# A change to a kernel

A Trainium2 kernel in Tile for eight cores. Each change is traced through the code before it is run; then its result is given, and at the end why.

## The inputs

From the reference program:

~~~python
kernel_name = 'mk_decoder_postln_d1_seqx_r8_ae8476'
~~~

The reference program's inputs, by name, type and shape, before any split over the cores:

~~~text
x: bfloat16 [16, 56, 128]
ctx_1024: bfloat16 [16, 1500, 128]
mask_1x1xSxS2_ff0: bfloat16 [1, 1, 56, 1500]
L0_attn_Wq: bfloat16 [128, 128]
L0_attn_bq: bfloat16 [128]
L0_attn_Wk: bfloat16 [128, 128]
L0_attn_bk: bfloat16 [128]
L0_attn_Wv: bfloat16 [128, 128]
L0_attn_bv: bfloat16 [128]
L0_attn_Wo: bfloat16 [128, 128]
L0_attn_bo: bfloat16 [128]
L0_attn_slopes: bfloat16 [16]
L0_xattn_Wq: bfloat16 [128, 128]
L0_xattn_bq: bfloat16 [128]
L0_xattn_Wk: bfloat16 [128, 128]
L0_xattn_bk: bfloat16 [128]
L0_xattn_Wv: bfloat16 [128, 128]
L0_xattn_bv: bfloat16 [128]
L0_xattn_Wo: bfloat16 [128, 128]
L0_xattn_bo: bfloat16 [128]
L0_ffn_shared_w1: bfloat16 [512, 128]
L0_ffn_shared_b1: bfloat16 [512]
L0_ffn_shared_w2: bfloat16 [128, 512]
L0_ffn_shared_b2: bfloat16 [128]
L0_ffn_router_w: bfloat16 [8, 128]
L0_ffn_router_b: bfloat16 [8]
L0_ffn_spec_w1: bfloat16 [8, 512, 128]
L0_ffn_spec_b1: bfloat16 [8, 512]
L0_ffn_spec_w2: bfloat16 [8, 128, 512]
L0_ffn_spec_b2: bfloat16 [8, 128]
~~~

## The kernel

This version passes the check below.

~~~python
import math
import ml_dtypes
import numpy as np
import concourse.bass as bass
import concourse.tile as tile
from concourse import mybir
BF = mybir.dt.bfloat16
F32 = mybir.dt.float32
AF = mybir.ActivationFunctionType
ALU = mybir.AluOpType
AX = mybir.AxisListType
NB = 2
Q = 56
TOK = NB * Q
D = 128
KT = 12
KP = 125
SK = 1500
NE = 8
FF = 512
REM = 12
EPS = 1e-5
GROUPS = [list(range(8))]
CORES = ("core_a", "core_b", "hbm")
def input_shard_spec():
    return {
        "x": (CORES, None, None),
        "ctx_1024": (CORES, None, None),
        "L0_ffn_spec_w1": (CORES, None, None),
        "L0_ffn_spec_w2": (CORES, None, None),
    }
def _tables():
    p = np.arange(128)
    own = ((p[:, None] % 64) // 8 == np.arange(8)[None, :]).astype(np.float32)
    kpos = np.zeros((128, 64), np.float32)
    lim = np.zeros((128, 2), np.float32)
    for base in (0, 64):
        kpos[base, :Q] = np.arange(Q) - (Q - 1)
        kpos[base + 1, :Q] = np.arange(Q)
        lim[base, 1] = 3e38
        lim[base + 1, 0] = -3e38
    m4 = ((p[:, None] % 32) // 8 == np.arange(4)[None, :]).astype(np.float32)
    bt = np.concatenate([np.eye(128, dtype=np.float32), own, kpos, lim, m4], axis=1)
    return bt.astype(ml_dtypes.bfloat16)
def kernel(tc, ins, outs):
    nc = tc.nc
    PE, DVE, ACT, POOL, SP = nc.tensor, nc.vector, nc.scalar, nc.gpsimd, nc.sync
    ins = {k: v[tuple(slice(None) for _ in v.shape)] for k, v in ins.items()}
    out = outs[0][:, :, :]
    bt_np = _tables()
    bt_d = nc.inline_tensor(bt_np, name="bt_tab")
    NBT = bt_np.shape[1]
    with (
        tc.sbuf_pool(name="cst", bufs=1) as cst,
        tc.sbuf_pool(name="wrk", bufs=1) as wrk,
        tc.sbuf_pool(name="prob", bufs=3) as prob,
        tc.manual_schedule(),
    ):
        psA_cm = tc.psum_pool(name="psA", bufs=8)
        psA = psA_cm.__enter__()
        def bank(name, dtype=F32):
            return psA.tile([128, 512] if dtype == F32 else [128, 1024], dtype, name=name, tag="a", bufs=8)
        bt = cst.tile([128, NBT], BF, name="bt")
        x_sb = cst.tile([TOK, D], BF, name="x_sb")
        w1 = [cst.tile([128, D], BF, name=f"w1_{i}") for i in range(4)]
        w2 = [cst.tile([128, D], BF, name=f"w2_{i}") for i in range(4)]
        ctxT = [cst.tile([128, SK], BF, name=f"ctxT{b}") for b in range(NB)]
        ctxr = cst.tile([NB * REM, D], BF, name="ctxr")
        bcol = [cst.tile([128, 1], BF, name=f"bcol{i}") for i in range(6)]
        sl = cst.tile([128, 8], BF, name="sl")
        msk = cst.tile([Q, SK], BF, name="msk")
        rtw = cst.tile([NE, D], BF, name="rtw")
        shw1 = cst.tile([128, 4, D], BF, name="shw1")
        shw2 = cst.tile([128, FF], BF, name="shw2")
        spw1 = cst.tile([128, 4, D], BF, name="spw1")
        spw2 = cst.tile([128, FF], BF, name="spw2")
        zrow = cst.tile([128, 3, D], BF, name="zrow")
        b2m = cst.tile([128, D], BF, name="b2m")
        b1r = cst.tile([128, D], BF, name="b1r")
        ones = cst.tile([128, 32], BF, name="ones")
        one0 = cst.tile([128, TOK], BF, name="one0")
        epsc = cst.tile([128, 1], F32, name="epsc")
        mhalf = cst.tile([128, 1], F32, name="mhalf")
        xT = wrk.tile([128, NB, 64], BF, name="xT")
        v1 = wrk.tile([128, 16, NB, 9], BF, name="v1")
        combp = wrk.tile([128, 128], BF, name="combp")
        SP.dma_start(out=x_sb[:], in_=ins["x"].rearrange("b q d -> (b q) d"))
        ACT.dma_start(out=bt[:], in_=bt_d[:, :])
        SP.dma_start(out=w1[0][:], in_=ins["L0_attn_Wq"])
        ACT.dma_start(out=w1[1][:], in_=ins["L0_attn_Wk"])
        SP.dma_start_transpose(out=ctxT[0][:, :SK - REM], in_=ins["ctx_1024"][0, :SK - REM])
        ACT.dma_start(out=w1[2][:], in_=ins["L0_attn_Wv"])
        ACT.dma_start(out=w2[1][:], in_=ins["L0_xattn_Wk"])
        ACT.preload_act_table_set("natural_log_exp_and_others")
        ACT.dma_start(out=w1[3][:], in_=ins["L0_attn_Wo"])
        ACT.dma_start(out=w2[2][:], in_=ins["L0_xattn_Wv"])
        SP.dma_start(out=ctxr[:], in_=ins["ctx_1024"][:, SK - REM:])
        SP.dma_start(out=w2[0][:], in_=ins["L0_xattn_Wq"])
        SP.dma_start(out=spw1[:], in_=ins["L0_ffn_spec_w1"][0].rearrange("(c p) d -> p c d", c=4))
        SP.dma_start(out=spw2[:], in_=ins["L0_ffn_spec_w2"][0])
        SP.dma_start(out=msk[:], in_=ins["mask_1x1xSxS2_ff0"][0, 0])
        SP.dma_start_transpose(out=ctxT[1][:, :SK - REM], in_=ins["ctx_1024"][1, :SK - REM])
        SP.dma_start(out=shw1[:], in_=ins["L0_ffn_shared_w1"].rearrange("(c p) d -> p c d", c=4))
        SP.dma_start(out=shw2[:], in_=ins["L0_ffn_shared_w2"])
        SP.dma_start(out=w2[3][:], in_=ins["L0_xattn_Wo"])
        for r in range(2):
            POOL.dma_start(out=sl[64 * r:64 * r + 64, :],
                           in_=ins["L0_attn_slopes"][8 * r:8 * r + 8].unsqueeze(0).to_broadcast([64, 8]))
        for i, n in enumerate(["L0_attn_bq", "L0_attn_bk", "L0_attn_bv", "L0_xattn_bk", "L0_xattn_bq", "L0_xattn_bv"]):
            POOL.dma_start(out=bcol[i][:], in_=ins[n].unsqueeze(1))
        DVE.memset(xT[:], 0.0)
        DVE.memset(v1[:], 0.0)
        for b in range(NB):
            DVE.memset(v1[64 * b:64 * b + Q, :, b, 8:9], 1.0)
        DVE.memset(epsc[:], EPS)
        DVE.memset(one0[:], 0.0)
        DVE.memset(one0[0:1, :], 1.0)
        DVE.memset(zrow[:], 0.0)
        DVE.memset(b1r[:], 0.0)
        DVE.memset(b2m[:], 0.0)
        DVE.memset(combp[:], 0.0)
        DVE.memset(combp[:, 8:9], 1.0)
        DVE.memset(ones[:], 1.0)
        DVE.memset(mhalf[:], -0.5)
        for i, n in enumerate(["L0_attn_bo", "L0_xattn_bo"]):
            POOL.dma_start(out=zrow[0:1, i], in_=ins[n].unsqueeze(0))
        POOL.dma_start(out=b2m[0:8], in_=ins["L0_ffn_spec_b2"])
        POOL.dma_start(out=b2m[8:9], in_=ins["L0_ffn_shared_b2"].unsqueeze(0))
        POOL.dma_start(out=zrow[0:1, 2, :NE], in_=ins["L0_ffn_router_b"].unsqueeze(0))
        POOL.dma_start(out=rtw[:], in_=ins["L0_ffn_router_w"])
        POOL.dma_start(out=b1r[0:4], in_=ins["L0_ffn_shared_b1"].rearrange("(c p) -> c p", c=4))
        POOL.dma_start(out=b1r[4:36], in_=ins["L0_ffn_spec_b1"].rearrange("e (c p) -> (e c) p", c=4))
        o = 0
        ident = bt[:, o:o + 128]; o += 128
        own8 = bt[:, o:o + 8]; o += 8
        kpos = bt[:, o:o + 64]; o += 64
        lim = bt[:, o:o + 2]; o += 2
        m4 = bt[:, o:o + 4]; o += 4
        def ln_stats(r, name):
            st = wrk.tile([TOK, 6], F32, name=name + "_st")
            mv = wrk.tile([TOK, 2], F32, name=name + "_mv")
            DVE.bn_stats(out=st[:], in_=r)
            DVE.bn_aggr(out=mv[:], in_=st[:])
            return mv
        def rstd_act(mv, name):
            rs = wrk.tile([TOK, 1], F32, name=name + "_rs")
            lv = wrk.tile([TOK, 1], F32, name=name + "_lv")
            ACT.activation(out=lv[:], in_=mv[:, 1:2], func=AF.Ln, bias=epsc[:TOK, 0:1])
            ACT.activation(out=rs[:], in_=lv[:], func=AF.Exp, scale=-0.5)
            return rs
        def rstd_pool(mv, name):
            rs = wrk.tile([TOK, 1], F32, name=name + "_rs")
            ve = wrk.tile([TOK, 1], F32, name=name + "_ve")
            DVE.tensor_scalar(out=ve[:], in0=mv[:, 1:2], scalar1=EPS, scalar2=None, op0=ALU.add)
            POOL.tensor_tensor(out=rs[:], in0=ve[:], in1=mhalf[:TOK], op=ALU.pow)
            return rs
        def normalise(mv, rs, r, o):
            DVE.tensor_scalar(out=o, in0=r, scalar1=mv[:, 0:1], scalar2=rs[:, 0:1], op0=ALU.subtract, op1=ALU.mult)
        def w_T(w, name, evict):
            pt = bank(name + "_p", BF)
            PE.transpose(pt[:, :D], w[:], ident)
            t = cst.tile([128, D], BF, name=name)
            evict(t[:], pt[:, :D])
            return t[:]
        def by_dve(o, i):
            DVE.tensor_copy(out=o, in_=i)
        def by_act(o, i):
            ACT.activation(out=o, in_=i, func=AF.Copy)
        def q_scale(qps, bias, name):
            qs = wrk.tile([128, TOK], BF, name=name + "_s")
            DVE.tensor_scalar(out=qs[:], in0=qps, scalar1=bias, scalar2=1.0 / math.sqrt(8.0), op0=ALU.add, op1=ALU.mult)
            return qs
        def q_block(qs, b, name):
            t = wrk.tile([128, 8, Q], BF, name=f"{name}_{b}")
            DVE.tensor_tensor(out=t[:], in0=qs[:, Q * b:Q * b + Q].unsqueeze(1).to_broadcast([128, 8, Q]),
                              in1=own[:], op=ALU.mult)
            return t
        own = cst.tile([128, 8, Q], BF, name="own")
        DVE.tensor_copy(out=own[:], in_=own8.unsqueeze(2).to_broadcast([128, 8, Q]))
        px = bank("px", BF)
        PE.transpose(px[:, :TOK], x_sb[:], ident[:TOK, :TOK])
        DVE.tensor_copy(out=xT[:, :, :Q], in_=px[:, :TOK].rearrange("p (b q) -> p b q", b=NB))
        wqT = w_T(w1[0], "wqT", by_dve)
        wkT = w_T(w1[1], "wkT", by_act)
        pq = bank("pq")
        PE.matmul(pq[:, :128], wqT, xT[:].rearrange("p b q -> p (b q)"), start=True, stop=True)
        pk = bank("pk")
        PE.matmul(pk[:, :128], wkT, xT[:].rearrange("p b q -> p (b q)"), start=True, stop=True)
        wvT = w_T(w1[2], "wvT", by_act)
        kT = wrk.tile([128, NB, 64], BF, name="kT")
        qs1 = wrk.tile([128, NB, Q], BF, name="qs1")
        DVE.tensor_scalar(out=qs1[:], in0=pq[:, :128].rearrange("p (b q) -> p b q", b=NB)[:, :, :Q], scalar1=bcol[0][:, 0:1],
                          scalar2=1.0 / math.sqrt(8.0), op0=ALU.add, op1=ALU.mult)
        ACT.activation(out=kT[:].rearrange("p b q -> p (b q)"), in_=pk[:, :128], func=AF.Identity, bias=bcol[1][:, 0:1])
        qs1f = qs1[:].rearrange("p b q -> p (b q)")
        qb1 = [q_block(qs1f, b, "qb1") for b in range(NB)]
        pv = bank("pv")
        PE.matmul(pv[:, :D], xT[:].rearrange("p b q -> p (b q)"), wvT, start=True, stop=True)
        slc = cst.tile([128, 8], BF, name="slc")
        DVE.tensor_scalar(out=slc[:], in0=sl[:], scalar1=lim[:, 0:1], scalar2=lim[:, 1:2], op0=ALU.max, op1=ALU.min)
        slr = cst.tile([128, 8, Q], BF, name="slr")
        ACT.activation(out=slr[:], in_=slc[:].unsqueeze(2).to_broadcast([128, 8, Q]), func=AF.Copy)
        s1 = [bank(f"s1_{r}") for r in range(2)]
        for b in range(NB):
            for r in range(2):
                PE.matmul(s1[r][64 * b:64 * b + 64, :448], kT[64 * r:64 * r + 64, b],
                          qb1[b][64 * r:64 * r + 64].rearrange("p h q -> p (h q)"), start=True, stop=False)
        for r in range(2):
            for b in range(NB):
                PE.matmul(s1[r][64 * b:64 * b + 64, :448], kpos[64 * r:64 * r + 64, :],
                          slr[64 * r:64 * r + 64].rearrange("p h q -> p (h q)"), start=False, stop=True)
        for b in range(NB):
            (by_act if b else by_dve)(v1[64 * b:64 * b + Q, :, b, 0:8], pv[64 * b:64 * b + Q, :D].rearrange("p (h d) -> p h d", d=8))
        p1 = wrk.tile([128, 2, 8, Q], BF, name="p1")
        for r in range(2):
            ACT.activation(out=p1[:, r].rearrange("p h q -> p (h q)"), in_=s1[r][:, :448], func=AF.Exp)
        wk2T = w_T(w2[1], "wk2T", by_dve)
        woT = w_T(w1[3], "woT", by_dve)
        prx = bank("prx", BF)
        PE.transpose(prx[:, :NB * REM], ctxr[:], ident[:NB * REM, :NB * REM])
        for b in range(NB):
            DVE.tensor_copy(out=ctxT[b][:, SK - REM:], in_=prx[:, REM * b:REM * b + REM])
        k2 = [cst.tile([128, SK], BF, name=f"k2_{b}") for b in range(NB)]
        v2 = [cst.tile([KP, KT, D], BF, name=f"v2_{b}") for b in range(NB)]
        def keys(b, h, evict):
            t = bank(f"pk2_{b}{h}")
            PE.matmul(t[:, :500], wk2T, ctxT[b][:, 500 * h:500 * h + 500], start=True, stop=True)
            if evict == "act":
                ACT.activation(out=k2[b][:, 500 * h:500 * h + 500], in_=t[:, :500], func=AF.Identity, bias=bcol[3][:, 0:1])
            else:
                DVE.tensor_scalar(out=k2[b][:, 500 * h:500 * h + 500], in0=t[:, :500], scalar1=bcol[3][:, 0:1],
                                  scalar2=None, op0=ALU.add)
        def values_in(b, h, t):
            for i in range(4):
                k = 4 * h + i
                PE.matmul(t[:KP, 128 * i:128 * i + 128], ctxT[b][:, KP * k:KP * k + KP], wv2T, start=True, stop=True)
            DVE.tensor_copy(out=v2[b][:, 4 * h:4 * h + 4].rearrange("p t d -> p (t d)"), in_=t[:KP, :])
        keys(0, 0, "dve")
        pn = bank("pn")
        for r in range(2):
            for h in range(8):
                e = 8 * r + h
                PE.matmul(pn[:Q, 18 * e:18 * e + 18], p1[:, r, h], v1[:, e].rearrange("p b n -> p (b n)"), start=True, stop=True)
        pn4 = pn[:Q, :288].rearrange("p (h b n) -> p h b n", h=16, b=NB)
        rd1 = wrk.tile([Q, 16, NB], F32, name="rd1")
        DVE.reciprocal(out=rd1[:], in_=pn4[:, :, :, 8])
        on1 = wrk.tile([Q, NB, 16, 8], BF, name="on1")
        DVE.tensor_tensor(out=on1[:].rearrange("p b h d -> p h b d"), in0=pn4[:, :, :, 0:8],
                          in1=rd1[:].unsqueeze(3).to_broadcast([Q, 16, NB, 8]), op=ALU.mult)
        for h in range(1, 3):
            keys(0, h, "act")
        pot = bank("pot", BF)
        for b in range(NB):
            PE.transpose(pot[:, Q * b:Q * b + Q], on1[:, b].rearrange("p h d -> p (h d)"), ident[:Q, :Q])
        oT = wrk.tile([128, TOK], BF, name="oT")
        DVE.tensor_scalar(out=oT[:], in0=pot[:, :TOK], scalar1=bcol[2][:, 0:1], scalar2=None, op0=ALU.add)
        po1 = bank("po1")
        PE.matmul(po1[:TOK, :D], one0[:], zrow[:, 0], start=True, stop=False)
        PE.matmul(po1[:TOK, :D], oT[:], woT, start=False, stop=True)
        r1 = wrk.tile([TOK, D], F32, name="r1")
        DVE.tensor_tensor(out=r1[:], in0=po1[:TOK, :D], in1=x_sb[:], op=ALU.add)
        mv1 = ln_stats(r1[:], "ln1")
        rs1 = rstd_act(mv1, "ln1")
        wv2T = w_T(w2[2], "wv2T", by_dve)
        wq2T = w_T(w2[0], "wq2T", by_dve)
        pm = bank("pm", BF)
        for t in range(KT):
            PE.transpose(pm[:KP, 64 * t:64 * t + Q], msk[:, KP * t:KP * t + KP], ident[:Q, :Q])
        em = cst.tile([KP, KT, Q], BF, name="em")
        ACT.activation(out=em[:], in_=pm[:KP, :768].rearrange("p (t q) -> p t q", t=KT)[:, :, :Q], func=AF.Exp)
        for h in range(3):
            keys(1, h, "act")
        x1b = wrk.tile([TOK, D], BF, name="x1b")
        normalise(mv1, rs1, r1[:], x1b[:])
        x1 = wrk.tile([TOK, D], F32, name="x1")
        px1 = bank("px1", BF)
        PE.transpose(px1[:, :TOK], x1b[:], ident[:TOK, :TOK])
        x1T = wrk.tile([128, TOK], BF, name="x1T")
        DVE.tensor_copy(out=x1T[:], in_=px1[:, :TOK])
        pq2 = bank("pq2")
        PE.matmul(pq2[:, :TOK], wq2T, x1T[:], start=True, stop=True)
        qs2 = q_scale(pq2[:, :TOK], bcol[4][:, 0:1], "qb2")
        qb2 = [q_block(qs2, 0, "qb2")]
        for h in range(3):
            values_in(0, h, bank(f"pv2_{h}"))
        own_w = cst.tile([128, 2 * FF], BF, name="own_w")
        sh_w = cst.tile([128, 2 * FF], BF, name="sh_w")
        all_w = cst.tile([128, NE, 2 * FF], BF, name="all_w")
        ally = wrk.tile([TOK, 8, D], BF, name="ally")
        DVE.tensor_copy(out=all_w[0:1, 0, 0:1], in_=ctxT[0][0:1, 0:1])
        DVE.tensor_copy(out=all_w[0:1, 0, 0:1], in_=ctxT[1][0:1, 0:1])
        cc_cm = tc.collective(replica_groups=GROUPS, shared_outs=[all_w[:], ally[:]], sems=2)
        cc = cc_cm.__enter__()
        recv_w, recv_y = cc.sems
        def expert_T(a, c2, dst, nm):
            pt = bank("pt_" + nm, BF)
            for c in range(4):
                PE.transpose(pt[:, 128 * c:128 * c + 128], a[:, c], ident)
                PE.transpose(pt[:, FF + 128 * c:FF + 128 * c + 128], c2[:, 128 * c:128 * c + 128], ident)
            DVE.tensor_copy(out=dst[:], in_=pt[:])
        expert_T(spw1, spw2, own_w, "sp")
        inc_w = cc.remote_dma_broadcast_einops(all_w[:], own_w[:], remote_sem=recv_w, repeat="R p f -> S p R f")
        expert_T(shw1, shw2, sh_w, "sh")
        prt = bank("prt", BF)
        PE.transpose(prt[:, :NE], rtw[:], ident[:NE, :NE])
        rtT = cst.tile([128, NE], BF, name="rtT")
        DVE.tensor_copy(out=rtT[:], in_=prt[:, :NE])
        wo2T = w_T(w2[3], "wo2T", by_dve)
        m4f = cst.tile([128, 4], F32, name="m4f")
        DVE.tensor_copy(out=m4f[:], in_=m4)
        w2m = cst.tile([128, 4, D], BF, name="w2m")
        for j in range(4):
            POOL.tensor_scalar(out=w2m[:, j], in0=wo2T, scalar1=m4f[:, j:j + 1], scalar2=1.0, op0=ALU.mult, op1=ALU.mult)
        bv2 = cst.tile([128, TOK], BF, name="bv2")
        POOL.tensor_copy(out=bv2[:], in_=bcol[5][:].to_broadcast([128, TOK]))
        band = cst.tile([128, 36, TOK], BF, name="band")
        for g in range(9):
            POOL.tensor_copy(out=band[:, 4 * g:4 * g + 4],
                             in_=ident[:, 4 * g:4 * g + 4].unsqueeze(2).to_broadcast([128, 4, TOK]))
        psA_cm.__exit__(None, None, None)
        psX_cm = tc.psum_pool(name="psX", bufs=1, reuse_waits="tile")
        psX = psX_cm.__enter__()
        un2 = wrk.tile([128, 4, NB, Q], BF, name="un2")
        NG = NB * 8
        probs, accs = {}, {}
        def scores(g):
            s2 = psX.tile([128, 3, 512], F32, name=f"s2_{g}", tag="sc", bufs=2)
            for k in range(3):
                u = 3 * g + k
                b, t, r = u // 24, (u % 24) // 2, u % 2
                PE.matmul(s2[:KP, k, :448], k2[b][64 * r:64 * r + 64, KP * t:KP * t + KP],
                          qb2[b][64 * r:64 * r + 64].rearrange("p h q -> p (h q)"), start=True, stop=True)
            p2 = prob.tile([KP, 3, 448], BF, name="p2")
            ACT.activation(out=p2[:], in_=s2[:KP, :, :448], func=AF.Exp)
            p3 = prob.tile([KP, 3, 448], BF, name="p3", bufs=5)
            k = 0
            while k < 3:
                u = 3 * g + k
                t = (u % 24) // 2
                n = 2 if (u % 2 == 0 and k < 2) else 1
                DVE.tensor_tensor(out=p3[:, k:k + n].rearrange("p r (h q) -> p (r h) q", q=Q),
                                  in0=p2[:, k:k + n].rearrange("p r (h q) -> p (r h) q", q=Q),
                                  in1=em[:, t].unsqueeze(1).to_broadcast([KP, 8 * n, Q]), op=ALU.mult)
                k += n
            probs[g] = p3
        def pv_tile(b, t):
            if t == 0:
                accs[b] = psX.tile([128, 512], F32, name=f"a2_{b}", tag="sm", bufs=2)
            acc = accs[b]
            us = [24 * b + 2 * t + r for r in range(2)]
            ps = [probs[u // 3][:, u % 3] for u in us]
            for i in range(2):
                for g in range(4):
                    cs = slice((g % 2) * 224, (g % 2) * 224 + 224)
                    lhs = v2[b][:, t, 32 * g:32 * g + 32] if i == 0 else ones[:KP, :32]
                    PE.matmul(acc[32 * g:32 * g + 32, 224 * i:224 * i + 224], lhs, ps[g // 2][:, cs],
                              start=(t == 0 and i == 0), stop=(t == KT - 1), skip_group_check=True)
        def after(j):
            if j == 0:
                qb2.append(q_block(qs2, 1, "qb2"))
                normalise(mv1, rs1, r1[:], x1[:])
            if j < 3:
                values_in(1, j, psX.tile([128, 512], F32, name=f"pv3_{j}", tag="sm", bufs=2))
        rd2 = [wrk.tile([128, 224], F32, name=f"rd2_{b}") for b in range(NB)]
        def scale_rows(b):
            DVE.tensor_tensor(out=un2[:, :, b], in0=accs[b][:, 0:224].rearrange("p (j q) -> p j q", j=4),
                              in1=rd2[b][:].rearrange("p (j q) -> p j q", j=4), op=ALU.mult)
        for j in range(NG // 2):
            scores(2 * j)
            after(j)
            scores(2 * j + 1)
            if j > 0:
                for i in range(3):
                    u = 3 * (j - 1) + i
                    pv_tile(u // KT, u % KT)
            if j >= 5 and j < 7:
                for c in range(2 * (j - 5), 2 * (j - 5) + 2):
                    DVE.reciprocal(out=rd2[0][:, 56 * c:56 * c + 56], in_=accs[0][:, 224 + 56 * c:224 + 56 * c + 56])
                if j == 6:
                    scale_rows(0)
        for i in range(3):
            u = 3 * (NG // 2 - 1) + i
            pv_tile(u // KT, u % KT)
        ld2 = wrk.tile([128, 224], F32, name="ld2")
        ACT.activation(out=ld2[:], in_=accs[1][:, 224:448], func=AF.Ln)
        ACT.activation(out=rd2[1][:], in_=ld2[:], func=AF.Exp, scale=-1.0)
        scale_rows(1)
        po2 = psX.tile([128, 512], F32, name="po2", tag="sm", bufs=2)
        PE.matmul(po2[:TOK, :D], one0[:], zrow[:, 1], start=True, stop=False)
        PE.matmul(po2[:TOK, :D], bv2[:], wo2T, start=False, stop=False)
        for j in range(4):
            PE.matmul(po2[:TOK, :D], un2[:, j].rearrange("p b q -> p (b q)"), w2m[:, j], start=False, stop=(j == 3))
        r2 = wrk.tile([TOK, D], F32, name="r2")
        DVE.tensor_tensor(out=r2[:], in0=po2[:TOK, :D], in1=x1[:], op=ALU.add)
        mv2 = ln_stats(r2[:], "ln2")
        rs2 = rstd_act(mv2, "ln2")
        ACT.preload_act_table(AF.Gelu_apprx_tanh)
        psX_cm.__exit__(None, None, None)
        psF_cm = tc.psum_pool(name="psF", bufs=1, reuse_waits="tile")
        psF = psF_cm.__enter__()
        def small(name, dtype=F32):
            return psF.tile([128, 512] if dtype == F32 else [128, 1024], dtype, name=name, tag="sm", bufs=2)
        groups = [[0], [1, 2], [3, 4], [5, 6], [7], [8]]
        hp = {}
        def h_bias(k):
            hp[k] = psF.tile([128, 2, 512], F32, name=f"ph{k}", tag="h", bufs=3)
            for i, e in enumerate(groups[k]):
                PE.matmul(hp[k][:, i, :448], b1r[:], band[:, 4 * e:4 * e + 4].rearrange("p c t -> p (c t)"),
                          start=True, stop=False, skip_group_check=True)
        def weights(e):
            return sh_w[:] if e == 0 else all_w[:, e - 1]
        def expert_h(k):
            n = len(groups[k])
            for i, e in enumerate(groups[k]):
                for c in range(4):
                    PE.matmul(hp[k][:, i, TOK * c:TOK * c + TOK], weights(e)[:, 128 * c:128 * c + 128], x2T[:, 0],
                              start=False, stop=(c == 3), skip_group_check=True)
            hg = wrk.tile([128, 2, 4, TOK], BF, name="hg", bufs=4)
            ACT.activation(out=hg[:, :n].rearrange("p n c t -> p n (c t)"), in_=hp[k][:, :n, :448], func=AF.Gelu_apprx_tanh)
            return hg
        def expert_y(k, hg):
            py = small(f"py{k}")
            for i, e in enumerate(groups[k]):
                ys = py[:TOK, D * i:D * i + D]
                for c in range(4):
                    PE.matmul(ys, hg[:, i, c], weights(e)[:, FF + 128 * c:FF + 128 * c + 128],
                              start=(c == 0), stop=(c == 3 and e > 0))
                if e == 0:
                    PE.matmul(ys, combT[:], b2m[:], start=False, stop=True)
            for i, e in enumerate(groups[k]):
                ys = py[:TOK, D * i:D * i + D]
                if e == 0:
                    DVE.tensor_tensor(out=accm[:], in0=ys, in1=x2[:], op=ALU.add)
                else:
                    DVE.scalar_tensor_tensor(out=accm[:], in0=ys, scalar=comb[:, e - 1:e], in1=accm[:],
                                             op0=ALU.mult, op1=ALU.add)
        for k in range(3):
            h_bias(k)
        x2b = wrk.tile([TOK, D], BF, name="x2b")
        normalise(mv2, rs2, r2[:], x2b[:])
        px2 = small("px2", BF)
        PE.transpose(px2[:, :TOK], x2b[:], ident[:TOK, :TOK])
        x2T = wrk.tile([128, 2, TOK], BF, name="x2T")
        DVE.tensor_copy(out=x2T[:, 0], in_=px2[:, :TOK])
        x2 = wrk.tile([TOK, D], F32, name="x2")
        normalise(mv2, rs2, r2[:], x2[:])
        x2l = wrk.tile([TOK, D], BF, name="x2l")
        DVE.tensor_tensor(out=x2l[:], in0=x2[:], in1=x2b[:], op=ALU.subtract)
        hgs = {0: expert_h(0)}
        cc.wait_inc(recv_w, inc_w, acquire=[all_w[:]])
        px3 = small("px3", BF)
        PE.transpose(px3[:, :TOK], x2l[:], ident[:TOK, :TOK])
        DVE.tensor_copy(out=x2T[:, 1], in_=px3[:, :TOK])
        hgs[1] = expert_h(1)
        plg = small("plg")
        PE.matmul(plg[:TOK, :NE], one0[:], zrow[:, 2, :NE], start=True, stop=False)
        for i in range(2):
            PE.matmul(plg[:TOK, :NE], x2T[:, i], rtT[:], start=False, stop=(i == 1))
        lg = wrk.tile([TOK, NE], F32, name="lg")
        DVE.tensor_copy(out=lg[:], in_=plg[:TOK, :NE])
        top = wrk.tile([TOK, 8], F32, name="top")
        DVE.max(out=top[:], in_=lg[:])
        hm = wrk.tile([TOK, 1], F32, name="hm")
        DVE.tensor_scalar(out=hm[:], in0=top[:, 0:1], scalar1=top[:, 1:2], scalar2=-0.5, op0=ALU.add, op1=ALU.mult)
        th = wrk.tile([TOK, NE], F32, name="th")
        ACT.activation(out=th[:], in_=lg[:], func=AF.Tanh, bias=hm[:, 0:1])
        DVE.memset(top[:, 2:8], 3e38)
        rep = wrk.tile([TOK, NE], F32, name="rep")
        DVE.match_replace(out=rep[:], in_to_replace=top[:], in_values=lg[:], imm_value=3e38)
        selm = wrk.tile([TOK, NE], F32, name="selm")
        DVE.tensor_scalar(out=selm[:], in0=rep[:], scalar1=3e38, scalar2=0.5, op0=ALU.is_equal, op1=ALU.mult)
        comb = wrk.tile([TOK, NE], F32, name="comb")
        DVE.scalar_tensor_tensor(out=comb[:], in0=th[:], scalar=1.0, in1=selm[:], op0=ALU.add, op1=ALU.mult)
        DVE.tensor_copy(out=combp[:TOK, 0:NE], in_=comb[:])
        hgs[2] = expert_h(2)
        h_bias(3)
        pct = small("pct", BF)
        PE.transpose(pct[:, :TOK], combp[:TOK], ident[:TOK, :TOK])
        combT = wrk.tile([128, TOK], BF, name="combT")
        DVE.tensor_copy(out=combT[:], in_=pct[:, :TOK])
        accm = wrk.tile([TOK, D], F32, name="accm")
        hgs[3] = expert_h(3)
        expert_y(0, hgs[0])
        expert_y(1, hgs[1])
        h_bias(4)
        hgs[4] = expert_h(4)
        expert_y(2, hgs[2])
        h_bias(5)
        hgs[5] = expert_h(5)
        for k in range(3, 6):
            expert_y(k, hgs[k])
        mv3 = ln_stats(accm[:], "ln3")
        rs3 = rstd_pool(mv3, "ln3")
        yb = wrk.tile([TOK, D], BF, name="yb")
        normalise(mv3, rs3, accm[:], yb[:])
        inc_y = cc.remote_dma_broadcast_einops(ally[:], yb[:], remote_sem=recv_y, repeat="R p f -> S p R f")
        cc.wait_inc(recv_y, inc_y, acquire=[ally[:]])
        cc_cm.__exit__(None, None, None)
        SP.dma_start(out=out.rearrange("b q d -> (b q) d").rearrange("(r t) d -> t r d", r=8), in_=ally[:])
        psF_cm.__exit__(None, None, None)
~~~

## The check

Each version is built for the chip and then run in the instruction-level simulator with its race detector on. The run must end, and the outputs must be finite and agree with the reference within bounds. A version can fail by a data race, a semaphore race, a deadlock, NaN or inf, wrong values, a read of memory that it has not written, or a refusal by the build. The simulator fills memory that was never written with NaN and refuses most reads of bytes that still belong to an earlier tile. Tile gives a tile its slot at its first write; tiles of one tag take their slots in the order in which the code first writes them, while other ready work may be reordered; a deadlock over slots is found when the kernel is built. The race detector takes semaphore waits and drains, with what follows from them, as order. Queue order serves between TensorE's matmuls and transposes, except in the row-tile case below; on another engine it does not order a compute instruction's write after an earlier compute instruction's read, whatever the distance. It also counts as data races, when nothing orders them, two engines on one PSUM bank and 32-partition quadrant, reads included; two matmuls from different row tiles of one tiling mode into one bank and quadrant; and two Pool instructions in which different Q7 cores both read or both write the same 16 partitions, the cores being counted from each operand's start partition. A wait on an engine's compute instruction covers its earlier compute instructions. Most reads of SBUF or PSUM bytes last written under another tensor's name are refused, padding included.

## Change 1, to the kernel above

~~~diff
--- before.py
+++ after.py
@@ -40,7 +40,8 @@
         lim[base, 1] = 3e38
         lim[base + 1, 0] = -3e38
     m4 = ((p[:, None] % 32) // 8 == np.arange(4)[None, :]).astype(np.float32)
-    bt = np.concatenate([np.eye(128, dtype=np.float32), own, kpos, lim, m4], axis=1)
+    eq = (p[:, None] % 64 == np.arange(Q)[None, :]).astype(np.float32)
+    bt = np.concatenate([np.eye(128, dtype=np.float32), own, kpos, lim, m4, eq], axis=1)
     return bt.astype(ml_dtypes.bfloat16)
 def kernel(tc, ins, outs):
     nc = tc.nc
@@ -69,6 +70,7 @@
         bcol = [cst.tile([128, 1], BF, name=f"bcol{i}") for i in range(6)]
         sl = cst.tile([128, 8], BF, name="sl")
         msk = cst.tile([Q, SK], BF, name="msk")
+        mskt = cst.tile([128, 2 * KP], BF, name="mskt")
         rtw = cst.tile([NE, D], BF, name="rtw")
         shw1 = cst.tile([128, 4, D], BF, name="shw1")
         shw2 = cst.tile([128, FF], BF, name="shw2")
@@ -88,26 +90,34 @@
         ACT.dma_start(out=bt[:], in_=bt_d[:, :])
         SP.dma_start(out=w1[0][:], in_=ins["L0_attn_Wq"])
         ACT.dma_start(out=w1[1][:], in_=ins["L0_attn_Wk"])
+        ACT.preload_act_table_set("natural_log_exp_and_others")
+        SP.dma_start(out=w1[2][:], in_=ins["L0_attn_Wv"])
+        SP.dma_start(out=w2[1][:], in_=ins["L0_xattn_Wk"])
         SP.dma_start_transpose(out=ctxT[0][:, :SK - REM], in_=ins["ctx_1024"][0, :SK - REM])
-        ACT.dma_start(out=w1[2][:], in_=ins["L0_attn_Wv"])
-        ACT.dma_start(out=w2[1][:], in_=ins["L0_xattn_Wk"])
-        ACT.preload_act_table_set("natural_log_exp_and_others")
         ACT.dma_start(out=w1[3][:], in_=ins["L0_attn_Wo"])
         ACT.dma_start(out=w2[2][:], in_=ins["L0_xattn_Wv"])
         SP.dma_start(out=ctxr[:], in_=ins["ctx_1024"][:, SK - REM:])
         SP.dma_start(out=w2[0][:], in_=ins["L0_xattn_Wq"])
+        SP.dma_start(out=msk[:], in_=ins["mask_1x1xSxS2_ff0"][0, 0])
+        SP.dma_start_transpose(out=ctxT[1][:, :SK - REM], in_=ins["ctx_1024"][1, :SK - REM])
         SP.dma_start(out=spw1[:], in_=ins["L0_ffn_spec_w1"][0].rearrange("(c p) d -> p c d", c=4))
         SP.dma_start(out=spw2[:], in_=ins["L0_ffn_spec_w2"][0])
-        SP.dma_start(out=msk[:], in_=ins["mask_1x1xSxS2_ff0"][0, 0])
-        SP.dma_start_transpose(out=ctxT[1][:, :SK - REM], in_=ins["ctx_1024"][1, :SK - REM])
         SP.dma_start(out=shw1[:], in_=ins["L0_ffn_shared_w1"].rearrange("(c p) d -> p c d", c=4))
         SP.dma_start(out=shw2[:], in_=ins["L0_ffn_shared_w2"])
         SP.dma_start(out=w2[3][:], in_=ins["L0_xattn_Wo"])
         for r in range(2):
+            SP.dma_start(out=mskt[64 * r:64 * r + Q], in_=ins["mask_1x1xSxS2_ff0"][0, 0, :, SK - 2 * KP:])
+        def bias_col(i, n):
+            POOL.dma_start(out=bcol[i][:], in_=ins[n].unsqueeze(1))
+        bias_col(0, "L0_attn_bq")
+        bias_col(1, "L0_attn_bk")
+        for r in range(2):
             POOL.dma_start(out=sl[64 * r:64 * r + 64, :],
                            in_=ins["L0_attn_slopes"][8 * r:8 * r + 8].unsqueeze(0).to_broadcast([64, 8]))
-        for i, n in enumerate(["L0_attn_bq", "L0_attn_bk", "L0_attn_bv", "L0_xattn_bk", "L0_xattn_bq", "L0_xattn_bv"]):
-            POOL.dma_start(out=bcol[i][:], in_=ins[n].unsqueeze(1))
+        bias_col(3, "L0_xattn_bk")
+        bias_col(2, "L0_attn_bv")
+        bias_col(4, "L0_xattn_bq")
+        bias_col(5, "L0_xattn_bv")
         DVE.memset(xT[:], 0.0)
         DVE.memset(v1[:], 0.0)
         for b in range(NB):
@@ -136,6 +146,7 @@
         kpos = bt[:, o:o + 64]; o += 64
         lim = bt[:, o:o + 2]; o += 2
         m4 = bt[:, o:o + 4]; o += 4
+        eq = bt[:, o:o + Q]; o += Q
         def ln_stats(r, name):
             st = wrk.tile([TOK, 6], F32, name=name + "_st")
             mv = wrk.tile([TOK, 2], F32, name=name + "_mv")
@@ -176,50 +187,6 @@
                               in1=own[:], op=ALU.mult)
             return t
         own = cst.tile([128, 8, Q], BF, name="own")
-        DVE.tensor_copy(out=own[:], in_=own8.unsqueeze(2).to_broadcast([128, 8, Q]))
-        px = bank("px", BF)
-        PE.transpose(px[:, :TOK], x_sb[:], ident[:TOK, :TOK])
-        DVE.tensor_copy(out=xT[:, :, :Q], in_=px[:, :TOK].rearrange("p (b q) -> p b q", b=NB))
-        wqT = w_T(w1[0], "wqT", by_dve)
-        wkT = w_T(w1[1], "wkT", by_act)
-        pq = bank("pq")
-        PE.matmul(pq[:, :128], wqT, xT[:].rearrange("p b q -> p (b q)"), start=True, stop=True)
-        pk = bank("pk")
-        PE.matmul(pk[:, :128], wkT, xT[:].rearrange("p b q -> p (b q)"), start=True, stop=True)
-        wvT = w_T(w1[2], "wvT", by_act)
-        kT = wrk.tile([128, NB, 64], BF, name="kT")
-        qs1 = wrk.tile([128, NB, Q], BF, name="qs1")
-        DVE.tensor_scalar(out=qs1[:], in0=pq[:, :128].rearrange("p (b q) -> p b q", b=NB)[:, :, :Q], scalar1=bcol[0][:, 0:1],
-                          scalar2=1.0 / math.sqrt(8.0), op0=ALU.add, op1=ALU.mult)
-        ACT.activation(out=kT[:].rearrange("p b q -> p (b q)"), in_=pk[:, :128], func=AF.Identity, bias=bcol[1][:, 0:1])
-        qs1f = qs1[:].rearrange("p b q -> p (b q)")
-        qb1 = [q_block(qs1f, b, "qb1") for b in range(NB)]
-        pv = bank("pv")
-        PE.matmul(pv[:, :D], xT[:].rearrange("p b q -> p (b q)"), wvT, start=True, stop=True)
-        slc = cst.tile([128, 8], BF, name="slc")
-        DVE.tensor_scalar(out=slc[:], in0=sl[:], scalar1=lim[:, 0:1], scalar2=lim[:, 1:2], op0=ALU.max, op1=ALU.min)
-        slr = cst.tile([128, 8, Q], BF, name="slr")
-        ACT.activation(out=slr[:], in_=slc[:].unsqueeze(2).to_broadcast([128, 8, Q]), func=AF.Copy)
-        s1 = [bank(f"s1_{r}") for r in range(2)]
-        for b in range(NB):
-            for r in range(2):
-                PE.matmul(s1[r][64 * b:64 * b + 64, :448], kT[64 * r:64 * r + 64, b],
-                          qb1[b][64 * r:64 * r + 64].rearrange("p h q -> p (h q)"), start=True, stop=False)
-        for r in range(2):
-            for b in range(NB):
-                PE.matmul(s1[r][64 * b:64 * b + 64, :448], kpos[64 * r:64 * r + 64, :],
-                          slr[64 * r:64 * r + 64].rearrange("p h q -> p (h q)"), start=False, stop=True)
-        for b in range(NB):
-            (by_act if b else by_dve)(v1[64 * b:64 * b + Q, :, b, 0:8], pv[64 * b:64 * b + Q, :D].rearrange("p (h d) -> p h d", d=8))
-        p1 = wrk.tile([128, 2, 8, Q], BF, name="p1")
-        for r in range(2):
-            ACT.activation(out=p1[:, r].rearrange("p h q -> p (h q)"), in_=s1[r][:, :448], func=AF.Exp)
-        wk2T = w_T(w2[1], "wk2T", by_dve)
-        woT = w_T(w1[3], "woT", by_dve)
-        prx = bank("prx", BF)
-        PE.transpose(prx[:, :NB * REM], ctxr[:], ident[:NB * REM, :NB * REM])
-        for b in range(NB):
-            DVE.tensor_copy(out=ctxT[b][:, SK - REM:], in_=prx[:, REM * b:REM * b + REM])
         k2 = [cst.tile([128, SK], BF, name=f"k2_{b}") for b in range(NB)]
         v2 = [cst.tile([KP, KT, D], BF, name=f"v2_{b}") for b in range(NB)]
         def keys(b, h, evict):
@@ -230,46 +197,95 @@
             else:
                 DVE.tensor_scalar(out=k2[b][:, 500 * h:500 * h + 500], in0=t[:, :500], scalar1=bcol[3][:, 0:1],
                                   scalar2=None, op0=ALU.add)
-        def values_in(b, h, t):
+        def values_mm(b, h, t):
             for i in range(4):
                 k = 4 * h + i
                 PE.matmul(t[:KP, 128 * i:128 * i + 128], ctxT[b][:, KP * k:KP * k + KP], wv2T, start=True, stop=True)
+        def values_out(b, h, t):
             DVE.tensor_copy(out=v2[b][:, 4 * h:4 * h + 4].rearrange("p t d -> p (t d)"), in_=t[:KP, :])
-        keys(0, 0, "dve")
+        px = bank("px", BF)
+        PE.transpose(px[:, :TOK], x_sb[:], ident[:TOK, :TOK])
+        DVE.tensor_copy(out=xT[:, :, :Q], in_=px[:, :TOK].rearrange("p (b q) -> p b q", b=NB))
+        wqT = w_T(w1[0], "wqT", by_dve)
+        DVE.tensor_copy(out=own[:], in_=own8.unsqueeze(2).to_broadcast([128, 8, Q]))
+        wkT = w_T(w1[1], "wkT", by_act)
+        pq = bank("pq")
+        PE.matmul(pq[:, :128], wqT, xT[:].rearrange("p b q -> p (b q)"), start=True, stop=True)
+        pk = bank("pk")
+        PE.matmul(pk[:, :128], wkT, xT[:].rearrange("p b q -> p (b q)"), start=True, stop=True)
+        kT = wrk.tile([128, NB, 64], BF, name="kT")
+        qs1 = wrk.tile([128, NB, Q], BF, name="qs1")
+        DVE.tensor_scalar(out=qs1[:], in0=pq[:, :128].rearrange("p (b q) -> p b q", b=NB)[:, :, :Q], scalar1=bcol[0][:, 0:1],
+                          scalar2=1.0 / math.sqrt(8.0), op0=ALU.add, op1=ALU.mult)
+        ACT.activation(out=kT[:].rearrange("p b q -> p (b q)"), in_=pk[:, :128], func=AF.Identity, bias=bcol[1][:, 0:1])
+        qs1f = qs1[:].rearrange("p b q -> p (b q)")
+        qb1 = [q_block(qs1f, b, "qb1") for b in range(NB)]
+        slc = cst.tile([128, 8], BF, name="slc")
+        POOL.tensor_scalar(out=slc[:], in0=sl[:], scalar1=lim[:, 0:1], scalar2=lim[:, 1:2], op0=ALU.max, op1=ALU.min)
+        slr = cst.tile([128, 8, Q], BF, name="slr")
+        ACT.activation(out=slr[:], in_=slc[:].unsqueeze(2).to_broadcast([128, 8, Q]), func=AF.Copy)
+        wvT = w_T(w1[2], "wvT", by_act)
+        s1 = [bank(f"s1_{r}") for r in range(2)]
+        for b in range(NB):
+            for r in range(2):
+                PE.matmul(s1[r][64 * b:64 * b + 64, :448], kT[64 * r:64 * r + 64, b],
+                          qb1[b][64 * r:64 * r + 64].rearrange("p h q -> p (h q)"), start=True, stop=False)
+        for r in range(2):
+            for b in range(NB):
+                PE.matmul(s1[r][64 * b:64 * b + 64, :448], kpos[64 * r:64 * r + 64, :],
+                          slr[64 * r:64 * r + 64].rearrange("p h q -> p (h q)"), start=False, stop=True)
+        pv = bank("pv")
+        PE.matmul(pv[:, :D], xT[:].rearrange("p b q -> p (b q)"), wvT, start=True, stop=True)
+        for b in range(NB):
+            DVE.tensor_copy(out=v1[64 * b:64 * b + Q, :, b, 0:8], in_=pv[64 * b:64 * b + Q, :D].rearrange("p (h d) -> p h d", d=8))
+        p1 = wrk.tile([128, 2, 8, Q], BF, name="p1")
+        for r in range(2):
+            ACT.activation(out=p1[:, r].rearrange("p h q -> p (h q)"), in_=s1[r][:, :448], func=AF.Exp)
+        wk2T = w_T(w2[1], "wk2T", by_dve)
+        woT = w_T(w1[3], "woT", by_dve)
+        prx = bank("prx", BF)
+        PE.transpose(prx[:, :NB * REM], ctxr[:], ident[:NB * REM, :NB * REM])
+        wv2T = w_T(w2[2], "wv2T", by_dve)
+        keys(0, 0, "act")
         pn = bank("pn")
-        for r in range(2):
+        def pn_half(r):
             for h in range(8):
                 e = 8 * r + h
                 PE.matmul(pn[:Q, 18 * e:18 * e + 18], p1[:, r, h], v1[:, e].rearrange("p b n -> p (b n)"), start=True, stop=True)
+        pn_half(0)
+        pn_half(1)
+        wq2T = w_T(w2[0], "wq2T", by_dve)
+        keys(0, 1, "act")
+        for b in range(NB):
+            DVE.tensor_copy(out=ctxT[b][:, SK - REM:], in_=prx[:, REM * b:REM * b + REM])
         pn4 = pn[:Q, :288].rearrange("p (h b n) -> p h b n", h=16, b=NB)
         rd1 = wrk.tile([Q, 16, NB], F32, name="rd1")
         DVE.reciprocal(out=rd1[:], in_=pn4[:, :, :, 8])
         on1 = wrk.tile([Q, NB, 16, 8], BF, name="on1")
         DVE.tensor_tensor(out=on1[:].rearrange("p b h d -> p h b d"), in0=pn4[:, :, :, 0:8],
                           in1=rd1[:].unsqueeze(3).to_broadcast([Q, 16, NB, 8]), op=ALU.mult)
-        for h in range(1, 3):
-            keys(0, h, "act")
+        keys(0, 2, "act")
+        po1 = bank("po1")
+        PE.matmul(po1[:TOK, :D], one0[:], zrow[:, 0], start=True, stop=False)
         pot = bank("pot", BF)
         for b in range(NB):
             PE.transpose(pot[:, Q * b:Q * b + Q], on1[:, b].rearrange("p h d -> p (h d)"), ident[:Q, :Q])
+        tv = [bank(f"pv2_{h}") for h in range(2)]
+        values_mm(0, 0, tv[0])
         oT = wrk.tile([128, TOK], BF, name="oT")
         DVE.tensor_scalar(out=oT[:], in0=pot[:, :TOK], scalar1=bcol[2][:, 0:1], scalar2=None, op0=ALU.add)
-        po1 = bank("po1")
-        PE.matmul(po1[:TOK, :D], one0[:], zrow[:, 0], start=True, stop=False)
         PE.matmul(po1[:TOK, :D], oT[:], woT, start=False, stop=True)
         r1 = wrk.tile([TOK, D], F32, name="r1")
         DVE.tensor_tensor(out=r1[:], in0=po1[:TOK, :D], in1=x_sb[:], op=ALU.add)
         mv1 = ln_stats(r1[:], "ln1")
         rs1 = rstd_act(mv1, "ln1")
-        wv2T = w_T(w2[2], "wv2T", by_dve)
-        wq2T = w_T(w2[0], "wq2T", by_dve)
+        values_out(0, 0, tv[0])
         pm = bank("pm", BF)
         for t in range(KT):
             PE.transpose(pm[:KP, 64 * t:64 * t + Q], msk[:, KP * t:KP * t + KP], ident[:Q, :Q])
         em = cst.tile([KP, KT, Q], BF, name="em")
         ACT.activation(out=em[:], in_=pm[:KP, :768].rearrange("p (t q) -> p t q", t=KT)[:, :, :Q], func=AF.Exp)
-        for h in range(3):
-            keys(1, h, "act")
+        values_mm(0, 1, tv[1])
         x1b = wrk.tile([TOK, D], BF, name="x1b")
         normalise(mv1, rs1, r1[:], x1b[:])
         x1 = wrk.tile([TOK, D], F32, name="x1")
@@ -281,42 +297,9 @@
         PE.matmul(pq2[:, :TOK], wq2T, x1T[:], start=True, stop=True)
         qs2 = q_scale(pq2[:, :TOK], bcol[4][:, 0:1], "qb2")
         qb2 = [q_block(qs2, 0, "qb2")]
-        for h in range(3):
-            values_in(0, h, bank(f"pv2_{h}"))
-        own_w = cst.tile([128, 2 * FF], BF, name="own_w")
-        sh_w = cst.tile([128, 2 * FF], BF, name="sh_w")
-        all_w = cst.tile([128, NE, 2 * FF], BF, name="all_w")
-        ally = wrk.tile([TOK, 8, D], BF, name="ally")
-        DVE.tensor_copy(out=all_w[0:1, 0, 0:1], in_=ctxT[0][0:1, 0:1])
-        DVE.tensor_copy(out=all_w[0:1, 0, 0:1], in_=ctxT[1][0:1, 0:1])
-        cc_cm = tc.collective(replica_groups=GROUPS, shared_outs=[all_w[:], ally[:]], sems=2)
-        cc = cc_cm.__enter__()
-        recv_w, recv_y = cc.sems
-        def expert_T(a, c2, dst, nm):
-            pt = bank("pt_" + nm, BF)
-            for c in range(4):
-                PE.transpose(pt[:, 128 * c:128 * c + 128], a[:, c], ident)
-                PE.transpose(pt[:, FF + 128 * c:FF + 128 * c + 128], c2[:, 128 * c:128 * c + 128], ident)
-            DVE.tensor_copy(out=dst[:], in_=pt[:])
-        expert_T(spw1, spw2, own_w, "sp")
-        inc_w = cc.remote_dma_broadcast_einops(all_w[:], own_w[:], remote_sem=recv_w, repeat="R p f -> S p R f")
-        expert_T(shw1, shw2, sh_w, "sh")
-        prt = bank("prt", BF)
-        PE.transpose(prt[:, :NE], rtw[:], ident[:NE, :NE])
-        rtT = cst.tile([128, NE], BF, name="rtT")
-        DVE.tensor_copy(out=rtT[:], in_=prt[:, :NE])
-        wo2T = w_T(w2[3], "wo2T", by_dve)
-        m4f = cst.tile([128, 4], F32, name="m4f")
-        DVE.tensor_copy(out=m4f[:], in_=m4)
-        w2m = cst.tile([128, 4, D], BF, name="w2m")
-        for j in range(4):
-            POOL.tensor_scalar(out=w2m[:, j], in0=wo2T, scalar1=m4f[:, j:j + 1], scalar2=1.0, op0=ALU.mult, op1=ALU.mult)
-        bv2 = cst.tile([128, TOK], BF, name="bv2")
-        POOL.tensor_copy(out=bv2[:], in_=bcol[5][:].to_broadcast([128, TOK]))
-        band = cst.tile([128, 36, TOK], BF, name="band")
-        for g in range(9):
-            POOL.tensor_copy(out=band[:, 4 * g:4 * g + 4],
-                             in_=ident[:, 4 * g:4 * g + 4].unsqueeze(2).to_broadcast([128, 4, TOK]))
+        keys(1, 0, "act")
+        keys(1, 1, "act")
+        values_out(0, 1, tv[1])
         psA_cm.__exit__(None, None, None)
         psX_cm = tc.psum_pool(name="psX", bufs=1, reuse_waits="tile")
         psX = psX_cm.__enter__()
@@ -325,14 +308,21 @@
         probs, accs = {}, {}
         def scores(g):
             s2 = psX.tile([128, 3, 512], F32, name=f"s2_{g}", tag="sc", bufs=2)
+            folded = g == NG - 1
             for k in range(3):
                 u = 3 * g + k
                 b, t, r = u // 24, (u % 24) // 2, u % 2
+                if folded:
+                    PE.matmul(s2[:KP, k, :448], mskc[64 * r:64 * r + Q, KP * (t - KT + 2):KP * (t - KT + 2) + KP],
+                              eqr[64 * r:64 * r + Q].rearrange("p h q -> p (h q)"), start=True, stop=False)
                 PE.matmul(s2[:KP, k, :448], k2[b][64 * r:64 * r + 64, KP * t:KP * t + KP],
-                          qb2[b][64 * r:64 * r + 64].rearrange("p h q -> p (h q)"), start=True, stop=True)
-            p2 = prob.tile([KP, 3, 448], BF, name="p2")
+                          qb2[b][64 * r:64 * r + 64].rearrange("p h q -> p (h q)"), start=not folded, stop=True)
+            p2 = prob.tile([KP, 3, 448], BF, name="p2", bufs=6)
             ACT.activation(out=p2[:], in_=s2[:KP, :, :448], func=AF.Exp)
-            p3 = prob.tile([KP, 3, 448], BF, name="p3", bufs=5)
+            if folded:
+                probs[g] = p2
+                return
+            p3 = prob.tile([KP, 3, 448], BF, name="p3", bufs=7)
             k = 0
             while k < 3:
                 u = 3 * g + k
@@ -355,36 +345,101 @@
                     lhs = v2[b][:, t, 32 * g:32 * g + 32] if i == 0 else ones[:KP, :32]
                     PE.matmul(acc[32 * g:32 * g + 32, 224 * i:224 * i + 224], lhs, ps[g // 2][:, cs],
                               start=(t == 0 and i == 0), stop=(t == KT - 1), skip_group_check=True)
-        def after(j):
-            if j == 0:
+        own_w = cst.tile([128, 2 * FF], BF, name="own_w")
+        sh_w = cst.tile([128, 2 * FF], BF, name="sh_w")
+        all_w = cst.tile([128, NE, 2 * FF], BF, name="all_w")
+        ally = wrk.tile([TOK, 8, D], BF, name="ally")
+        DVE.tensor_copy(out=all_w[0:1, 0, 0:1], in_=ctxT[0][0:1, 0:1])
+        DVE.tensor_copy(out=all_w[0:1, 0, 0:1], in_=ctxT[1][0:1, 0:1])
+        cc_cm = tc.collective(replica_groups=GROUPS, shared_outs=[all_w[:], ally[:]], sems=2)
+        cc = cc_cm.__enter__()
+        recv_w, recv_y = cc.sems
+        late = {}
+        def spare(name, dtype=F32):
+            return psX.tile([128, 512] if dtype == F32 else [128, 1024], dtype, name=name, tag="sm", bufs=2)
+        def expert_T(a, c2, dst, nm):
+            pt = spare("pt_" + nm, BF)
+            for c in range(4):
+                PE.transpose(pt[:, 128 * c:128 * c + 128], a[:, c], ident)
+                PE.transpose(pt[:, FF + 128 * c:FF + 128 * c + 128], c2[:, 128 * c:128 * c + 128], ident)
+            DVE.tensor_copy(out=dst[:], in_=pt[:])
+        def late_values(b, h):
+            t = spare(f"pvl_{b}{h}")
+            values_mm(b, h, t)
+            values_out(b, h, t)
+        def late_keys(b, h):
+            t = spare(f"pkl_{b}{h}")
+            PE.matmul(t[:, :500], wk2T, ctxT[b][:, 500 * h:500 * h + 500], start=True, stop=True)
+            DVE.tensor_scalar(out=k2[b][:, 500 * h:500 * h + 500], in0=t[:, :500], scalar1=bcol[3][:, 0:1],
+                              scalar2=None, op0=ALU.add)
+        def small_weights():
+            pt = spare("pt_w", BF)
+            PE.transpose(pt[:, :NE], rtw[:], ident[:NE, :NE])
+            PE.transpose(pt[:, 128:256], w2[3][:], ident)
+            late["w"] = t = cst.tile([128, 256], BF, name="rt_wo2")
+            DVE.tensor_copy(out=t[:, :NE], in_=pt[:, :NE])
+            DVE.tensor_copy(out=t[:, 128:], in_=pt[:, 128:256])
+            m4f = cst.tile([128, 4], F32, name="m4f")
+            DVE.tensor_copy(out=m4f[:], in_=m4)
+            late["wm"] = w2m = cst.tile([128, 4, D], BF, name="w2m")
+            for j in range(4):
+                POOL.tensor_scalar(out=w2m[:, j], in0=t[:, 128:], scalar1=m4f[:, j:j + 1], scalar2=1.0,
+                                   op0=ALU.mult, op1=ALU.mult)
+        bv2 = cst.tile([128, TOK], BF, name="bv2")
+        POOL.tensor_copy(out=bv2[:], in_=bcol[5][:].to_broadcast([128, TOK]))
+        eqr = cst.tile([128, 8, Q], BF, name="eqr")
+        POOL.tensor_copy(out=eqr[:], in_=eq.unsqueeze(1).to_broadcast([128, 8, Q]))
+        band = cst.tile([128, 36, TOK], BF, name="band")
+        mskc = cst.tile([128, 2 * KP], BF, name="mskc")
+        def after(g):
+            if g == 0:
+                late_values(0, 2)
+            elif g == 1:
+                expert_T(spw1, spw2, own_w, "sp")
+                late["inc_w"] = cc.remote_dma_broadcast_einops(all_w[:], own_w[:], remote_sem=recv_w,
+                                                               repeat="R p f -> S p R f")
+                for e in range(9):
+                    POOL.tensor_copy(out=band[:, 4 * e:4 * e + 4],
+                                     in_=ident[:, 4 * e:4 * e + 4].unsqueeze(2).to_broadcast([128, 4, TOK]))
+            elif g == 2:
                 qb2.append(q_block(qs2, 1, "qb2"))
+                late_keys(1, 2)
+            elif g in (3, 4, 5):
+                late_values(1, g - 3)
+            elif g == 6:
+                small_weights()
                 normalise(mv1, rs1, r1[:], x1[:])
-            if j < 3:
-                values_in(1, j, psX.tile([128, 512], F32, name=f"pv3_{j}", tag="sm", bufs=2))
+            elif g == 7:
+                expert_T(shw1, shw2, sh_w, "sh")
+            elif g == 12:
+                for r in range(2):
+                    DVE.tensor_scalar(out=mskc[64 * r:64 * r + Q], in0=mskt[64 * r:64 * r + Q], scalar1=-3e38,
+                                      scalar2=None, op0=ALU.max)
         rd2 = [wrk.tile([128, 224], F32, name=f"rd2_{b}") for b in range(NB)]
         def scale_rows(b):
             DVE.tensor_tensor(out=un2[:, :, b], in0=accs[b][:, 0:224].rearrange("p (j q) -> p j q", j=4),
                               in1=rd2[b][:].rearrange("p (j q) -> p j q", j=4), op=ALU.mult)
-        for j in range(NG // 2):
-            scores(2 * j)
-            after(j)
-            scores(2 * j + 1)
-            if j > 0:
+        scores(0)
+        scores(1)
+        for g in range(NG):
+            after(g)
+            if g % 2 == 1:
                 for i in range(3):
-                    u = 3 * (j - 1) + i
+                    u = 3 * (g // 2) + i
                     pv_tile(u // KT, u % KT)
-            if j >= 5 and j < 7:
-                for c in range(2 * (j - 5), 2 * (j - 5) + 2):
-                    DVE.reciprocal(out=rd2[0][:, 56 * c:56 * c + 56], in_=accs[0][:, 224 + 56 * c:224 + 56 * c + 56])
-                if j == 6:
+                if g == 11:
                     scale_rows(0)
-        for i in range(3):
-            u = 3 * (NG // 2 - 1) + i
-            pv_tile(u // KT, u % KT)
+            if 8 <= g < 10 + 2:
+                c = g - 8
+                DVE.reciprocal(out=rd2[0][:, 56 * c:56 * c + 56], in_=accs[0][:, 224 + 56 * c:224 + 56 * c + 56])
+            if g + 2 < NG:
+                scores(g + 2)
         ld2 = wrk.tile([128, 224], F32, name="ld2")
         ACT.activation(out=ld2[:], in_=accs[1][:, 224:448], func=AF.Ln)
         ACT.activation(out=rd2[1][:], in_=ld2[:], func=AF.Exp, scale=-1.0)
         scale_rows(1)
+        wo2T, rtT, w2m = late["w"][:, 128:], late["w"][:, :NE], late["wm"]
+        inc_w = late["inc_w"]
         po2 = psX.tile([128, 512], F32, name="po2", tag="sm", bufs=2)
         PE.matmul(po2[:TOK, :D], one0[:], zrow[:, 1], start=True, stop=False)
         PE.matmul(po2[:TOK, :D], bv2[:], wo2T, start=False, stop=False)
@@ -455,7 +510,7 @@
         plg = small("plg")
         PE.matmul(plg[:TOK, :NE], one0[:], zrow[:, 2, :NE], start=True, stop=False)
         for i in range(2):
-            PE.matmul(plg[:TOK, :NE], x2T[:, i], rtT[:], start=False, stop=(i == 1))
+            PE.matmul(plg[:TOK, :NE], x2T[:, i], rtT, start=False, stop=(i == 1))
         lg = wrk.tile([TOK, NE], F32, name="lg")
         DVE.tensor_copy(out=lg[:], in_=plg[:TOK, :NE])
         top = wrk.tile([TOK, 8], F32, name="top")
~~~

### Trace

1. Hunks in order.
 - `_tables` appends `eq` (56 columns), sliced after `m4`.
 - New tile `mskt` [128, 250] BF.
 - DMA order changes: `w1[2]` and `w2[1]` move to SP, `msk` and `ctxT[1]` come earlier, and two `mskt` loads are added on SP. The Pool bias and slope loads are reordered.
 - The self-attention front is moved. `slc` goes to POOL, both `v1` copies go to DVE, and `values_in` splits into `values_mm` and `values_out`.
 - `keys(1,2)`, `values(0,2)`, the expert transposes and the small weights move into psX, tag "sm" (2 slots).
 - `scores` gains a folded mask for g = 15. `p2` bufs go 3→6 and `p3` bufs go 5→7.
 - The collective is entered after psX opens. `rt_wo2` replaces `rtT` and `wo2T`; `eqr` and `mskc` are new.
 - The main loop runs g = 0..15 with scores two ahead. The reciprocals of `rd2[0]` become one per g.

2. Table and mask loads. Is every byte of `mskt` that is read also written? The two DMAs write partitions 0..55 and 64..119. The clamp reads `mskt[64 * r:64 * r + Q]`, the same ranges, and writes the same ranges of `mskc`. The folded matmul reads `mskc[64 * r:64 * r + Q]`. Partitions 56..63 and 120..127 are never read. `eqr` is written whole from `eq`, which the `bt` DMA covers because `NBT` follows the array's shape.

3. DMA reorder. Are transposes now on two streams? Both `dma_start_transpose` calls are still on SP, so there is one stream. The Trainium skill on DMA warns of corruption only between transposing streams; ordinary DMAs beside one need nothing. The tail columns of `ctxT[b]` are written from `prx` after `keys(0,1)` and before `keys(0,2)`, which reads columns 1000..1499. `keys(0,1)` stops at column 999. This closes.

4. `POOL.tensor_scalar(out=slc[:], in0=sl[:], scalar1=lim[:, 0:1], ...)`. All operands are SBUF, so there is no PSUM violation. The two pointer scalars are both BF, one dtype. The existing Pool `tensor_scalar` uses the fp32 `m4f`. The skill states bf16 pointer scalars for VectorE only, and does not say for Pool. This remains a small open risk of refusal, not a finding.

5. Names before use. `wv2T` is now made before `keys(0, 0, "act")`, and the first `values_mm` follows it. `mskc` and `eqr` are closure names bound before scores(0) is called. `wo2T`, `rtT` and `inc_w` are bound from `late` after the loop; `after(1)` and `after(6)` fill it. `w2m` is bound there too. `late["w"]` columns 0..7 and 128..255 are written, and only those are read.

6. Main loop readiness.
 - scores(8) is issued at g = 6 and needs `qb2[1]`, appended at g = 2.
 - scores(13), issued at g = 11, is the first to read `k2[1]` beyond column 999: u = 40 gives t = 8, column 1000. `late_keys(1, 2)` ran at g = 2.
 - `pv_tile` at g = 5 covers u = 6, 7, 8 and needs `v2[0]` third 2, written at g = 0.
 - At g = 9, u = 12 needs `v2[1]` third 0, written at g = 3.
 - At g = 15, u = 21..23 needs probs up to 15, made at g = 13.

7. Tag "sm", two slots. g = 0 `pvl_02` and g = 1 `pt_sp` use both. `a2_0` then takes the slot `pvl_02` frees. The temporaries of g = 2..7 pass through the other slot one at a time. At g = 9, `a2_1` takes that other slot after `pt_sh` is copied. `po2` takes the slot of `a2_0`, whose last reads come at g = 11. Each tile is released by reads already issued, so there is no slot cycle. "sc" has 2 × 3 banks plus 2, which fills the 8.

8. Folded mask at g = 15: u = 45, 46, 47 give t = 10, 11, 11 and r = 1, 0, 1. The columns `KP * (t - KT + 2)` are 0, 125, 125, inside 250. `mskc` is written at g = 12 and scores(15) is issued at g = 13. The eq rows start the group and the key rows add with start False. Both matmuls of one bank begin at the same partition 64r, so they are not in different row tiles. Clamped −3e38 plus a score stays finite in fp32 and its exp is 0. The p2 tile is stored directly in `probs[15]`, with 6 buffers.

9. Reciprocals of `rd2[0]`. Is the accumulator complete? `accs[0]` ends at u = 11, issued at g = 7 (u = 9, 10, 11). The first reciprocal is at g = 8, after it. The reciprocal trips run by `if 8 <= g < 10 + 2:` with `c = g - 8`:
 - g = 8 writes columns 0..55.
 - g = 9 writes 56..111.
 - g = 10 writes 112..167.
 - g = 11 writes 168..223.

10. Where does `scale_rows(0)` fall? It sits inside `if g % 2 == 1:` as `if g == 11: scale_rows(0)`, which precedes the reciprocal `if` of the same trip. At g = 11 the order is therefore `pv_tile` for u = 15..17, then `scale_rows(0)`, then the c = 3 reciprocal.
 `scale_rows(0)` reads `rd2[b][:].rearrange("p (j q) -> p j q", j=4)`, all 224 columns. Columns 168..223, the j = 3 block, have no writer yet.

11. Could anything else have written those bytes? `rd2_0` is a uniquely named tile in `wrk` with bufs=1, and the only writes to it are the four reciprocals. Could reordering save it? The read is traced before the c = 3 write, so the tracked dependency is write-after-read: the reciprocal must wait for `scale_rows`. DVE program order agrees, and no schedule that keeps the traced dependencies puts the write first. The previous code ran reciprocals c = 2, 3 and only then `if j == 6: scale_rows(0)`, so the inversion is new.

12. Consequence. The read covers 56 columns on all 128 partitions of memory never written, which the simulator holds as NaN. The product would put NaN into `un2[:, 3, 0]`, which feeds the `w2m[:, 3]` matmul into `po2` and every batch-0 token. The first event is the unwritten read itself; the NaN is its result.

13. Remaining places. `rd2[1]` is written whole by the Exp before `scale_rows(1)`. `inc_w` is issued at g = 1, after the collective is entered. `prob` is now 6 × 2688 + 7 × 2688 = 34,944 bytes; `all_w` at 16,384 bytes is the largest other tile, so the total stays far from 208 KiB.

14. Weighing. The read of `rd2[0]` columns 168..223 at g = 11 before their only write is certain on every schedule. The Pool bf16 scalar of step 4 is merely unconfirmed. The forecast is a failure by reading memory never written, which may also show as NaN.

Verdict before the run: it reads memory that it has not written, or goes out of bounds (chance of passing: 3 in 100).

### Result

The version read memory that it had not written, or went out of bounds.

~~~text
concourse.bass_interp.WorkerFailure: Worker process crashed during simulation: 1 (exit code 1), 2 (exit code 1), 3 (exit code 1), 4 (exit code 1), 5 (exit code 1), 6 (exit code 1), 7 (exit code 1), 8 (exit code 1)
Worker 1 raised RuntimeError: Attempt to read data for sbuf tensor rd2_0_384 (id: 85) accessed memory that's partially uninitialized
(The other workers' errors are in this exception's `raised`, and on stderr.)
~~~

## Trying a fix

Step 10 found this fault. The message's `rd2_0_384` is the tile `rd2_0`, partially uninitialized because columns 168..223 lack a writer when `scale_rows(0)` runs at g == 11. A repair must put the c = 3 reciprocal before that call; moving the call below the reciprocal `if` keeps the new pacing.

~~~diff
--- before.py
+++ after.py
@@ -428,9 +428,9 @@
                     u = 3 * (g // 2) + i
                     pv_tile(u // KT, u % KT)
-                if g == 11:
-                    scale_rows(0)
             if 8 <= g < 10 + 2:
                 c = g - 8
                 DVE.reciprocal(out=rd2[0][:, 56 * c:56 * c + 56], in_=accs[0][:, 224 + 56 * c:224 + 56 * c + 56])
+                if g == 11:
+                    scale_rows(0)
             if g + 2 < NG:
                 scores(g + 2)
~~~

All four reciprocals, c = 0..3, now precede `scale_rows(0)` in program order, so its 224 columns are written. It stays in the g = 11 trip, before `scores(13)`, and `po2` still takes the slot of `a2_0` after its last read. No tile or byte is added. The remaining risk is a fault that the crash hid, such as one in the folded mask, which closed in the trace. Chance of passing: 85 in 100.

The patched version passed the check.

The run confirms that the unwritten read is gone and that no fault behind it fails the check; the patched version was not run on a chip. The patch cures the fault and gives up no part of the change, as `scale_rows(0)` only follows one more reciprocal in its trip. The reciprocal block could instead have moved ahead of `if g % 2 == 1:`, since `accs[0]` is complete after g = 7.

## Why change 1 failed

The deciding rule is the check's: never-written memory may as a rule not be read. Traced order fixes it here, since the later write depends on the earlier read as write-after-read.

The kernel before the change ran reciprocals c = 2 and 3 in its trip j = 6 before its `if j == 6:` called `scale_rows(0)`.

A chip would be harmed too: by the code, the j = 3 block of `un2` for batch 0 would be scaled by whatever bytes SBUF held, giving wrong attention output. Not run on a chip.

The trace in hindsight. The forecast before the first run was right, and steps 9 to 11 decided it.

The failing run reached simulation, so the build accepted Pool's `slc` with its bf16 scalars, the doubt left in step 4, and found no slot deadlock, as step 7 held. The patched version keeps those lines and passed.

To carry over. When a loop is re-pipelined and a tile is filled in slices over several trips, check that the full-width read stands in program order after every slice write, the one in its own trip included.
